# A change to a kernel

A Trainium2 kernel in raw Bass. Each change is traced through the code before it is run; then its result is given, and at the end why.

## The inputs

From the reference program:

~~~python
kernel_name = 'mk_vit_tower_d1_tok_img1024_r4_1ed54f'
~~~

The reference program's inputs, by name, type and shape:

~~~text
x: float32 [64, 3, 224, 224]
L0_tok_W: float32 [768, 256]
L0_attn_in_w: float32 [256, 256]
L0_attn_in_b: float32 [256]
L0_attn_mod_w1: float32 [256, 1024]
L0_attn_mod_b1: float32 [1024]
L0_attn_mod_w2: float32 [1024, 256]
L0_attn_mod_b2: float32 [256]
L0_attn_kernel: float32 [256, 64]
L0_attn_out_w: float32 [256, 256]
L0_attn_out_b: float32 [256]
L0_ffn_base_W: float32 [256, 256]
L0_ffn_base_b: float32 [256]
L0_ffn_shared_A: float32 [16, 256]
L0_ffn_shared_B: float32 [256, 16]
L0_ffn_routed_A: float32 [6, 16, 256]
L0_ffn_routed_B: float32 [6, 256, 16]
L0_ffn_router_W: float32 [6, 256]
L0_ffn_router_b: float32 [6]
~~~

## The kernel

This version passes the check below. Parts that the changes do not touch are left out, as marked.

~~~python
from collections import namedtuple
from contextlib import ExitStack
import numpy as np
import concourse.bass as bass
from concourse import mybir
F32 = mybir.dt.float32
F32R = mybir.dt.float32r
I32 = mybir.dt.int32
ACT = mybir.ActivationFunctionType
ALU = mybir.AluOpType
AX_X = mybir.AxisListType.X
P = 128
IMAGES, CHANNELS, SIDE, PATCH = 64, 3, 224, 16
GRID = SIDE // PATCH
N_TOK = GRID * GRID
FLAT = CHANNELS * PATCH * PATCH
DIM = 256
HID = 1024
TAPS = 64
EXPERTS, RANK = 6, 16
# ... lines 21 to 25 left out
PAIR = 2
GROUPS = IMAGES // PAIR
GT = PAIR * N_TOK
KT = FLAT // P
DH = DIM // P
HC = HID // P
# ... lines 32 to 34 left out
BANK = 512
TILE = 128
TILES = 3
N_TILES = IMAGES * N_TOK // TILE
ROUNDS = GROUPS + 1
H_SLOTS = 12
# ... lines 41 to 47 stand in the diff
EXP2_POLY = (0.0001546734499, 0.001340038947, 0.009618036033,
             0.05550327361, 0.2402265108, 0.6931472066)
LN_STEPS = 16
# ... lines 51 to 53 left out
IN, UP, TURN_GATED, OUT, DOWN = (0, 1), (2, 3, 4, 5, 6, 8, 9, 10), 7, 11, (12, 13)
USES = 14
QUAD = 4
QUADS = (tuple(range(N_TILES - 2 * QUAD, N_TILES - QUAD)), tuple(range(N_TILES - QUAD, N_TILES)))
# ... lines 58 to 64 stand in the diff
    done = 0
    while done < n:
        at = (start + done) % ring
        length = min(n - done, ring - at)
        yield done, at, length
# ... lines 70 to 76 stand in the diff
    with ctx:
        def sb(name, shape, dt=F32):
            return ctx.enter_context(nc.sbuf_tensor(name, shape, dt))
        def sem(name):
            return ctx.enter_context(nc.semaphore(name))
        def pair(name, shape):
            return sb(name + "_h", shape, F32R), sb(name + "_l", shape, F32R)
        tokw_h, tokw_l = pair("tokw", [P, KT, DIM])
        inw_h, inw_l = pair("inw", [P, DH, DIM])
# ... lines 86 to 93 left out
        ident = sb("ident", [P, P])
        rank_thr = sb("rank_thr", [P, TILES * EXPERTS * EXPERTS])
        router_bias = sb("router_bias", [P, TILES * EXPERTS])
        out_bias = sb("out_bias", [P, DIM])
        biases = sb("biases", [P, 2 * DH + HC])
# ... lines 99 to 101 left out
        patches = sb("patches", [P, KT, TILES * TILE])
        patches_h, patches_l = pair("patches", [P, KT, TILES * TILE])
        h_sb = sb("h_sb", [P, H_SLOTS, DIM])
        norm1 = sb("norm1", [P, TILES, DIM])
        norm2 = sb("norm2", [P, TILES, DIM])
        x1_h, x1_l = pair("x1", [P, DH, X1_RING])
# ... lines 108 to 118 left out
        bn = sb("bn", [P, 2, TILES, 6])
        mean_var = sb("mean_var", [P, 2, TILES, 2])
        ln_tmp = sb("ln_tmp", [P, 15, 2, TILES])
# ... lines 122 to 159 left out
        rotating = ctx.enter_context(nc.psum_tensor("rotating", [P, 3, BANK], F32))
        turn = ctx.enter_context(nc.psum_tensor("turn", [P, 2, BANK], F32))
        rows_ps = ctx.enter_context(nc.psum_tensor("rows_ps", [P, 3, BANK], F32))
        rows_flat = rows_ps[:, :, :].rearrange("p b n -> p (b n)")
        def bank(i, use):
            return rotating[:, (USES * i + use) % 3]
# ... lines 166 to 170 left out
        quad_base = ((rotating[:, 0], rows_ps[:, 0]), (turn[:, 0], turn[:, 1]))
# ... lines 172 to 183 stand in the diff
        patches_in = sem("patches_in")
# ... lines 185 to 191 left out
        tok_w_hi = sem("tok_w_hi")
        weight_hi = sem("weight_hi")
# ... lines 194 to 200 stand in the diff
        base_sum = sem("base_sum")
        pe_embed = sem("pe_embed")
        pe_turn_x1 = sem("pe_turn_x1")
        pe_in = sem("pe_in")
# ... lines 205 to 214 left out
        act_patches_hi = sem("act_patches_hi")
        act_norm1 = sem("act_norm1")
# ... lines 217 to 231 left out
        act_x1_hi = sem("act_x1_hi")
# ... lines 233 to 240 left out
        dve_h = sem("dve_h")
        dve_first_h = sem("dve_first_h")
        dve_ln = sem("dve_ln")
        dve_norm2 = sem("dve_norm2")
        dve_x1_lo = sem("dve_x1_lo")
# ... lines 246 to 262 left out
        blocks = lambda w: w.rearrange("(k p) n -> p k n", p=P)
        flat_prod = prod[:, :, :].rearrange("p a n -> p (a n)")
        flat_spec = spec_y[:, :, :].rearrange("p a n -> p (a n)")
        flat_mod = modulated[:, :, :, :].rearrange("p m a t -> p (m a t)")
        flat_fold = folded[:, :, :, :, :].rearrange("p m x a t -> p (m x a t)")
        flat_proj = x_proj[:, :, :].rearrange("p m t -> p (m t)")
# ... lines 269 to 283 stand in the diff
        half = HID // 2
        splits = {
# ... lines 286 to 295 left out
            "out_w": [(blocks(out_w), place(flat_spec, 0, DH, DIM), outw_h[:, :, :], outw_l[:, :, :])],
# ... lines 297 to 304 stand in the diff
            def weight(n):
                for src, waiting, hi, lo in splits[n]:
                    sp.dma_start(waiting, src).then_inc(weight_in[n], 16)
# ... lines 308 to 346 stand in the diff
                if i + 2 < ROUNDS:
                    load_patches(i + 2)
                else:
                    sp.wait_ge(pool_patches_lo, KT * (ROUNDS - 2))
                    sp.dma_start(quad_thr, quad_rank_thr_d).then_inc(quad_consts, 16)
# ... lines 352 to 360 left out
            sp.wait_ge(result_out, 16 * (GROUPS - 2 + 3))
        @block.gpsimd
        def _(pool):
            def split_lo(n):
                pool.wait_ge(weight_hi, ORDER.index(n) + 1)
# ... lines 366 to 375 stand in the diff
                pool.tensor_tensor(gelu_l[:, 2 * j:2 * j + 2, :], gelu[:, 2 * j:2 * j + 2, :],
# ... lines 377 to 397 left out
            pool.memset(gated_h[ROUTED:ROUTED + 1, :].bitcast(F32), 1.0).then_inc(ones_row, 1)
# ... lines 399 to 414 stand in the diff
                        pool.wait_ge(gate_done, tail + 1)
# ... lines 416 to 433 left out
        def _(act):
            def split_hi(n):
                act.wait_ge(weight_in[n], 32 if n == "dft" else 16 * len(splits[n]))
                if n == "base":
                    act.wait_ge(base_sum, DH)
# ... lines 439 to 457 stand in the diff
                for off, at, n in ring_spans(tiles[0] * TILE, len(tiles) * TILE, X1_RING):
                    ins = act.activation(x1_h[:, :, at:at + n], turn[:, :, off:off + n], ACT.Copy)
                ins.then_inc(act_x1_hi, 1)
            def project(g):
                for m in range(DH):
                    act.wait_ge(pe_in, DH * g + m + 1)
                    if m == 0:
# ... lines 465 to 477 stand in the diff
                    act.wait_ge(gelu_lo_late, 2 * (g - 1) + k // 2 - 1)
                act.activation(gelu[:, k, :], bank(g + 1, UP[k])[:, 0:GT], ACT.Gelu,
                               bias=b1_bias[:, k:k + 1]).then_inc(act_gelu, 1)
            def gelu_hi(g, j):
                act.wait_ge(act_gelu, HC * g + 2 * j + 2)
                act.activation(gelu_h[:, 2 * j:2 * j + 2, :], gelu[:, 2 * j:2 * j + 2, :], ACT.Copy)\
                    .then_inc(act_gelu_hi, 1)
# ... lines 485 to 503 left out
            def last_fold_hi():
                for x in range(2):
                    act.wait_ge(pe_turn_fold, GROUPS + 1)
                    act.activation(fold_h[:, x, :], turn[0:NF, x, :], ACT.Copy).then_inc(act_fold_hi, 1)
            def last_y_hi():
                off, at, n = next(ring_spans((GROUPS - 1) * GT, GT, Y_RING))
                for m in range(DH):
                    act.wait_ge(dve_y, DH * (GROUPS - 1) + m + 1)
# ... lines 512 to 518 stand in the diff
                                         scale=ln_tmp[:, 0, t // 2, t % 2:t % 2 + 1])
# ... lines 520 to 537 left out
            def gated_hi(d, ps):
                n = len(output_tiles(d)) * TILE
                act.wait_ge(pe_turn_gated, d + 1)
# ... lines 541 to 579 stand in the diff
                gelu_hi(mid, 1)
# ... lines 581 to 583 left out
# ... lines 584 to 597 stand in the diff
# ... lines 598 to 626 left out
# ... lines 627 to 638 stand in the diff
                for k in range(KT):
                    dve.wait_ge(act_patches_hi, KT + k + 1)
                    dve.tensor_tensor(second_l[:, k, :], second_wait[:, k, :], second_h[:, k, :].bitcast(F32),
                                      ALU.subtract).then_inc(dve_first_lo, 1)
            def split_inw():
                dve.wait_ge(weight_hi, ORDER.index("in_w") + 1)
                for src, waiting, hi, lo in splits["in_w"]:
                    dve.tensor_tensor(lo, waiting, hi.bitcast(F32), ALU.subtract).then_inc(inw_lo, 1)
            def base_sums():
# ... lines 648 to 676 stand in the diff
                    slot = tiles[1] % H_SLOTS
                    dve.tensor_tensor(h_sb[:, slot:slot + 2, :],
# ... lines 679 to 695 stand in the diff
                for t, j in enumerate(output_tiles(d)):
                    ins = dve.bn_stats(bn[:, which, t, :], h_sb[:, j % H_SLOTS, :])
                return ins
            def layer_norm_scales(e, stats, norms, n, meanwhile=None):
# ... lines 700 to 737 left out
            def normalise(d, norm, which):
                for t, j in enumerate(output_tiles(d)):
# ... lines 740 to 745 stand in the diff
                for off, at, n in ring_spans(tiles[0] * TILE, len(tiles) * TILE, X1_RING):
                    ins = dve.tensor_tensor(x1_l[:, :, at:at + n], turn[:, :, off:off + n],
                                            x1_h[:, :, at:at + n].bitcast(F32), ALU.subtract)
                ins.then_inc(dve_x1_lo, 1)
# ... lines 750 to 829 left out
            def modulate(g, m):
                dve.wait_ge(pe_w2, DH * g + m + 1)
                dve.wait_ge(act_in, DH * g + m + 1)
                if g > 0:
# ... lines 834 to 840 stand in the diff
            def fold_lo(g):
                dve.wait_ge(act_fold_hi, g + 1)
                dve.tensor_tensor(fold_l[:, :, :], turn[0:NF, :, :], fold_h[:, :, :].bitcast(F32),
                                  ALU.subtract).then_inc(dve_fold_lo, 1)
# ... lines 845 to 893 left out
            def last_fold():
                dve.wait_ge(dve_mod, DH * (GROUPS - 1) + 2)
                fwd = modulated[:, 1, :, 1:NF]
                back = modulated[:, 1, :, N_TOK - 1:N_TOK - NF:-1]
                dve.tensor_tensor(folded[:, 1, 0, :, 1:NF], fwd, back, ALU.add)
                dve.tensor_copy(folded[:, 1, 0, :, 0:1], modulated[:, 1, :, 0:1])
                dve.tensor_tensor(folded[:, 1, 1, :, 1:NF], fwd, back, ALU.subtract).then_inc(dve_last_fold, 1)
# ... lines 901 to 931 left out
# ... lines 932 to 938 stand in the diff
                                            ln_tmp[:, 1, t // 2, t % 2:t % 2 + 1], ALU.mult, ALU.add)
# ... lines 940 to 967 left out
            def finish(d, rows):
                tiles = output_tiles(d)
                slot, n = tiles[0] % H_SLOTS, len(tiles)
                dve.wait_ge(pe_ffn, d + 1)
                hs = h_sb[:, slot, :]
                dve.tensor_tensor(hs, rows[:, 0, 0:DIM], hs, ALU.add).then_inc(dve_first_row, 1)
                hs = h_sb[:, slot + 1:slot + n, :]
                dve.tensor_tensor(hs, rows[:, 1:n, 0:DIM], hs, ALU.add).then_inc(dve_result, 1)
            dve.memset(y_h[:, 0, 0:BANK].bitcast(F32), 1.0).then_inc(clock_ones, 1)
# ... lines 977 to 991 stand in the diff
# ... lines 992 to 1008 left out
# ... lines 1009 to 1020 stand in the diff
                x1_lo(i + 1)
# ... lines 1022 to 1040 left out
            quad_mixer(0, 0, 0)
# ... lines 1042 to 1048 stand in the diff
            spectrum_of_y(last)
# ... lines 1050 to 1053 left out
            quad_mixer(1, 1, 0)
# ... lines 1055 to 1061 stand in the diff
            quad_gate(1)
# ... lines 1063 to 1065 left out
        def _(pe):
            def mm3(ps, w_h, w_l, x_h, x_l, first, last, onto_read=False):
                pe.matmul(ps, w_h, x_h, start=first, stop=False, skip_group_check=onto_read)
                pe.matmul(ps, w_h, x_l, start=False, stop=False, skip_group_check=onto_read)
                return pe.matmul(ps, w_l, x_h, start=False, stop=last, skip_group_check=onto_read)
            def embed_block(ps, high, low, t, k):
# ... lines 1072 to 1107 stand in the diff
                for m in range(DH):
                    for t in range(len(output_tiles(d))):
                        ins = pe.transpose(ps[:, m, t * TILE:(t + 1) * TILE], norm[:, t, m * P:(m + 1) * P],
# ... lines 1111 to 1135 stand in the diff
                    ins = mm3(bank(g + 1, UP[k])[:, 0:GT], w1_h[:, c, k * P:(k + 1) * P],
                              w1_l[:, c, k * P:(k + 1) * P], x1_h[:, c, x1], x1_l[:, c, x1], c == 0, c == DH - 1)
# ... lines 1138 to 1144 stand in the diff
                    elif m == 0 and c in (4, 6):
# ... lines 1146 to 1251 left out
            def keep_clock(ps, n, row=w1_h[:, 0, 0:BANK]):
                for _ in range(n):
                    pe.matmul(ps[:, 0:BANK], row[:, 0:P], row, start=True, stop=True)
# ... lines 1255 to 1283 left out
            def mixer_tiles(d, two, one):
                tiles = output_tiles(d)
                mixer_out(tiles[0], two[:, 0:DIM])
                mixer_out(tiles[1], two[:, DIM:2 * DIM]).then_inc(pe_out, 1)
                if len(tiles) == 3:
# ... lines 1289 to 1318 stand in the diff
                if in_range(mid - 1):
# ... lines 1320 to 1326 left out
                mlp_up(mid, 2)
# ... lines 1328 to 1333 stand in the diff
                    turn_gated(tail, bank(i, TURN_GATED))
# ... lines 1335 to 1341 left out
# ... lines 1342 to 1356 stand in the diff
                    mixer_tiles(back, rows_ps[:, 2], bank(i, OUT)[:, 0:DIM])
# ... lines 1358 to 1437 left out
    earlier = np.tril(np.ones((EXPERTS, EXPERTS)), -1) * -TINY
# ... lines 1439 to 1450 left out
def kernel(**inputs):
    import concourse.bacc as bacc
    from concourse.bass_utils import run_bass_kernel_spmd
# ... lines 1454 to 1469 stand in the diff
        "w2": a[pre + "attn_mod_w2"],
# ... lines 1471 to 1492 left out
~~~

## The check

Each version is built for the chip and then run in the instruction-level simulator with its race detector on. The run must end, and the outputs must be finite and agree with the reference within bounds. A version can fail by a data race, a semaphore race, a deadlock, NaN or inf, wrong values, a read of memory that it has not written, or a refusal by the build. The simulator fills memory that was never written with NaN and refuses most reads of bytes that still belong to an earlier tile. The race detector takes semaphore waits and drains, with what follows from them, as order. Queue order serves between TensorE's matmuls and transposes, except in the row-tile case below; on another engine it does not order a compute instruction's write after an earlier compute instruction's read, whatever the distance. It also counts as data races, when nothing orders them, two engines on one PSUM bank and 32-partition quadrant, reads included; two matmuls from different row tiles of one tiling mode into one bank and quadrant; and two Pool instructions in which different Q7 cores both read or both write the same 16 partitions, the cores being counted from each operand's start partition. A wait on an engine's compute instruction covers its earlier compute instructions. Most reads of SBUF or PSUM bytes last written under another tensor's name are refused, padding included.

## Change 1, to the kernel above

~~~diff
--- before.py
+++ after.py
@@ -41,7 +41,7 @@
 X1_RING = 2 * GT
 Y_TILES = 5
 Y_RING = Y_TILES * TILE
-CHUNK = 2
+CHUNKS = ((0, 1), (1, 2), (2, 4), (4, 6))
 RSQRT_MAGIC, RSQRT_K1, RSQRT_K2 = 1595932665.0, 0.703952253, 2.38924456
 TINY = 1.1754944e-38
 LOG2_E, ROUND, LEAST_EXP, EXP_BIAS, EXP_UNIT = 1.4426950408889634, 1.5 * 2.0 ** 23, -87.0, 127.0, 2.0 ** 23
@@ -58,7 +58,7 @@
 GateRoom = namedtuple("GateRoom", "n wide small cmp thr bias gated")
 TURN_AT = 5
 def intake_tiles(r):
-    return ((0, 1, 2), (3, 4))[r] if r < 2 else (3 * r - 1, 3 * r, 3 * r + 1)
+    return {0: (0, 1, 2, 3), 2: (4, 5, 6, 7)}[r] if r < 3 else (3 * r - 1, 3 * r, 3 * r + 1)
 def output_tiles(d):
     return tuple(range(3 * d, min(3 * d + 3, N_TILES)))
 def ring_spans(start, n, ring):
@@ -70,7 +70,7 @@
         done += length
 def in_range(g):
     return 0 <= g < GROUPS
-def tower_program(nc: bass.Bass, x_first, x_second, x_rest, tok_w, in_w, w1, w2, taps_t, out_w, base_wt,
+def tower_program(nc: bass.Bass, x_first, x_second, x_third, x_fourth, x_rest, tok_w, in_w, w1, w2, taps_t, out_w, base_wt,
                   shared_a, shared_bt, route_w, routed_bt, biases_d, out_bias_d, router_bias_d, quad_router_bias_d, ident_d,
                   cos_fwd_d, sin_fwd_d, cos_inv_d, sin_inv_d, cos_tap_d, sin_tap_d, rank_thr_d, quad_rank_thr_d, out):
     ctx = ExitStack()
@@ -172,12 +172,15 @@
         quad_turned = ((rotating[0:ROUTED, 2, 0:BANK // 2], rotating[0:ROUTED, 2, BANK // 2:BANK]),
                        (rows_ps[0:ROUTED, 1, 0:BANK // 2], rotating[0:ROUTED, 1, 0:BANK // 2]))
         inverted = turn[:, :, :].rearrange("p m (i x t) -> p m i x t", i=PAIR, x=2)
-        tok_w_in = [sem(f"tok_w_in{n}") for n in range(KT // CHUNK)]
-        first_in = [sem(f"first_in{n}") for n in range(KT // CHUNK)]
+        tok_w_in = [sem(f"tok_w_in{n}") for n in range(len(CHUNKS))]
+        first_in = [sem(f"first_in{n}") for n in range(len(CHUNKS))]
         second_in = sem("second_in")
+        third_in = sem("third_in")
         weight_in = {n: sem(n + "_in") for n in ("in_w", "w1", "w2", "dft", "route", "out_w", "routedb", "base")}
         ident_in = sem("ident_in")
         setup_in = sem("setup_in")
+        shared_in = sem("shared_in")
+        biases_in = sem("biases_in")
         out_bias_in = sem("out_bias_in")
         const_in = sem("const_in")
         quad_consts = sem("quad_consts")
@@ -194,7 +197,10 @@
         tok_w_lo = sem("tok_w_lo")
         weight_lo = sem("weight_lo")
         inw_lo = sem("inw_lo")
+        w1_lo = sem("w1_lo")
+        w2_hi = sem("w2_hi")
         w2_lo = sem("w2_lo")
+        dve_first_norm = sem("dve_first_norm")
         dve_first_lo = sem("dve_first_lo")
         setup_mm = sem("setup_mm")
         spectrum_ready = sem("spectrum_ready")
@@ -269,15 +275,23 @@
         flat_gelu = gelu[:, :, :].rearrange("p k t -> p (k t)")
         flat_norm2 = norm2[:, :, :].rearrange("p t d -> p (t d)")
         place = lambda a, start, k, n: a[:, start:start + k * n].rearrange("p (k n) -> p k n", k=k)
-        tokw_wait = [place(flat_prod, 0, CHUNK, DIM), place(flat_prod, CHUNK * DIM, CHUNK, DIM),
-                     place(flat_spec, 0, CHUNK, DIM)]
+        tokw_wait = [place(flat_prod, a * DIM, b - a, DIM) if b <= 4 else place(flat_spec, (a - 4) * DIM, b - a, DIM)
+                     for a, b in CHUNKS]
+        tokw_f = [flat_prod[:, k * DIM:(k + 1) * DIM] if k < 4 else flat_spec[:, (k - 4) * DIM:(k - 3) * DIM]
+                  for k in range(KT)]
         second_wait = h_sb[:, H_SLOTS - KT:H_SLOTS, :]
         second_h = gelu_h[:, :, :].rearrange("p k t -> p (k t)")[:, 0:KT * DIM].rearrange("p (k t) -> p k t", k=KT)
         second_l = gelu_l[:, :, :].rearrange("p k t -> p (k t)")[:, 0:KT * DIM].rearrange("p (k t) -> p k t", k=KT)
         taps = flat_gelu[0:TAPS, HID:HID + DIM]
         tap_mats = flat_gelu[0:TAPS, HID + DIM:HID + DIM + 2 * NF].rearrange("p (c f) -> p c f", c=2)
-        shared_a_sb = flat_fold[0:RANK, 2 * DIM:3 * DIM]
-        shared_bt_sb = flat_proj[0:RANK, 2 * DIM:3 * DIM]
+        third = place(flat_gelu, HID + 5 * DIM, KT, TILE)
+        shared_a_sb = h_sb[0:RANK, 4, :]
+        shared_bt_sb = h_sb[0:RANK, 5, :]
+        first_rows = [rows_flat[:, 0:DIM], rows_flat[:, DIM:2 * DIM], rows_flat[:, 2 * DIM:3 * DIM],
+                      rotating[:, 0, 0:DIM]]
+        next_rows = [rows_ps[:, 2, 0:DIM], rows_ps[:, 2, DIM:2 * DIM], rows_flat[:, 0:DIM], rows_flat[:, DIM:2 * DIM]]
+        def norm1_of(r, t):
+            return norm1[:, t, :] if t < TILES else flat_proj[:, 2 * DIM:3 * DIM] if r == 0 else norm2[:, 0, :]
         dft_wait = flat_mod[0:NF, 2 * DIM:2 * DIM + 2 * NF].rearrange("p (c f) -> p c f", c=2)
         base_wait = place(flat_prod, 0, DH, DIM)
         w1_v, w2_v = blocks(w1), blocks(w2)
@@ -297,8 +311,9 @@
             "routedb": [(routed_bt, flat_prod[0:ROUTED + 1, 2 * DIM:3 * DIM], routedb_h[:, :], routedb_l[:, :])],
             "base": [(blocks(base_wt), base_wait, wide_h[:, :, 0:DIM], wide_l[:, :, 0:DIM])],
         }
-        ORDER = list(splits)
-        SETUP_LOADS, CONST_LOADS = 5, 5
+        ORDER = [n for n in splits if n != "w2"]
+        LATER = ORDER[2:]
+        SETUP_LOADS, SHARED_LOADS, CONST_LOADS = 3, 2, 4
         block = ctx.enter_context(nc.Block())
         @block.sync
         def _(sp):
@@ -308,39 +323,41 @@
             def load_patches(r):
                 if r == 2:
                     sp.wait_ge(dve_first_lo, KT)
+                    sp.dma_start(patches[:, :, 0:2 * TILE], x_fourth).then_inc(patches_in, 16)
                 else:
                     sp.wait_ge(pool_patches_lo, KT * (r - 2))
-                sp.dma_start(patches[:, :, :], x_rest[r - 2]).then_inc(patches_in, 16)
+                    sp.dma_start(patches[:, :, :], x_rest[r - 3]).then_inc(patches_in, 16)
             def store(d):
                 tiles = output_tiles(d)
                 sp.wait_ge(dve_result, d + 1)
                 slot = tiles[0] % H_SLOTS
                 sp.dma_start(out_v[:, tiles[0]:tiles[-1] + 1, :], h_sb[:, slot:slot + len(tiles), :])\
                     .then_inc(result_out, 16)
-            for n in range(KT // CHUNK):
-                ks = slice(n * CHUNK, (n + 1) * CHUNK)
-                sp.dma_start(tokw_wait[n], blocks(tok_w)[:, ks, :]).then_inc(tok_w_in[n], 16)
-                sp.dma_start(patches[:, ks, :], x_first[:, ks, :]).then_inc(first_in[n], 16)
+            for n, (a, b) in enumerate(CHUNKS):
+                sp.dma_start(tokw_wait[n], blocks(tok_w)[:, a:b, :]).then_inc(tok_w_in[n], 16)
+                sp.dma_start(patches[:, a:b, :], x_first[:, a:b, :]).then_inc(first_in[n], 16)
             sp.dma_start(second_wait, x_second).then_inc(second_in, 16)
-            sp.dma_start(ident[:, :], ident_d).then_inc(ident_in, 16)
-            sp.dma_start(out_bias[:, :], out_bias_d).then_inc(out_bias_in, 16)
             weight("in_w")
+            sp.dma_start(third, x_third).then_inc(third_in, 16)
             sp.dma_start(taps, taps_t).then_inc(setup_in, 16)
             sp.dma_start(tap_mats[:, 0, :], cos_tap_d).then_inc(setup_in, 16)
             sp.dma_start(tap_mats[:, 1, :], sin_tap_d).then_inc(setup_in, 16)
-            sp.dma_start(shared_a_sb, shared_a).then_inc(setup_in, 16)
-            sp.dma_start(shared_bt_sb, shared_bt).then_inc(setup_in, 16)
+            sp.dma_start(ident[:, :], ident_d).then_inc(ident_in, 16)
             weight("w1")
+            sp.dma_start(out_bias[:, :], out_bias_d).then_inc(out_bias_in, 16)
             load_patches(2)
+            sp.dma_start(biases[:, :], biases_d).then_inc(biases_in, 16)
             weight("w2")
-            sp.dma_start(biases[:, :], biases_d).then_inc(const_in, 16)
+            sp.dma_start(shared_a_sb, shared_a).then_inc(shared_in, 16)
+            sp.dma_start(shared_bt_sb, shared_bt).then_inc(shared_in, 16)
             sp.dma_start(inverse[:, 0, :], cos_inv_d).then_inc(const_in, 16)
             sp.dma_start(inverse[:, 1, :], sin_inv_d).then_inc(const_in, 16)
             sp.dma_start(rank_thr[:, :], rank_thr_d).then_inc(const_in, 16)
             sp.dma_start(router_bias[:, :], router_bias_d).then_inc(const_in, 16)
             sp.dma_start(dft_wait[:, 0, :], cos_fwd_d).then_inc(weight_in["dft"], 16)
             sp.dma_start(dft_wait[:, 1, :], sin_fwd_d).then_inc(weight_in["dft"], 16)
-            sp.wait_ge(tok_w_lo, KT // CHUNK)
+            sp.wait_ge(tok_w_lo, len(CHUNKS))
+            sp.wait_ge(pe_embed, 4)
             for n in ("route", "out_w", "routedb", "base"):
                 weight(n)
             for i in range(1, GROUPS):
@@ -366,10 +383,15 @@
                 for src, waiting, hi, lo in splits[n]:
                     ins = pool.tensor_tensor(lo, waiting, hi.bitcast(F32), ALU.subtract)
                 ins.then_inc(weight_lo, 1)
+            def split_w1():
+                pool.wait_ge(weight_hi, ORDER.index("w1") + 1)
+                for src, waiting, hi, lo in splits["w1"]:
+                    pool.tensor_tensor(lo, waiting, hi.bitcast(F32), ALU.subtract).then_inc(w1_lo, 1)
             def patches_lo(r, ks):
+                n = 2 * TILE if r == 2 else TILES * TILE
                 for k in ks:
                     pool.wait_ge(act_patches_hi, KT * r + k + 1)
-                    pool.tensor_tensor(patches_l[:, k, :], patches[:, k, :], patches_h[:, k, :].bitcast(F32),
+                    pool.tensor_tensor(patches_l[:, k, 0:n], patches[:, k, 0:n], patches_h[:, k, 0:n].bitcast(F32),
                                        ALU.subtract).then_inc(pool_patches_lo, 1)
             def gelu_lo(g, j):
                 pool.wait_ge(act_gelu_hi, 4 * g + j + 1)
@@ -399,16 +421,15 @@
             pool.memset(gated_l[ROUTED:ROUTED + 1, :].bitcast(F32), 0.0).then_inc(ones_row, 1)
             pool.wait_ge(ones_row, 2)
             pool.memset(gate_small[:, 0, :], 0.0).then_inc(table_zero, 1)
-            pool.wait_ge(dve_ln, 2 * LN_STEPS)
-            split_lo("w1")
+            pool.wait_ge(dve_ln, LN_STEPS)
+            split_w1()
             patches_lo(2, range(KT))
-            pool.wait_ge(setup_mm, 2 + DH)
-            pool.wait_ge(weight_lo, 1)
+            pool.wait_ge(w1_lo, len(splits["w1"]))
             pool.memset(folded[:, :, :, :, :], 0.0).then_inc(pad_zero, 1)
             for i in range(1, GROUPS):
                 mid, tail = i - 1, i - 3
                 if i == 1:
-                    for n in ORDER[3:]:
+                    for n in LATER:
                         split_lo(n)
                 else:
                     if in_range(tail):
@@ -439,19 +460,36 @@
                 for src, waiting, hi, lo in splits[n]:
                     ins = act.activation(hi, waiting, ACT.Copy)
                 ins.then_inc(weight_hi, 1)
-            def patches_hi(r):
+            def split_w2_hi(pieces):
+                act.wait_ge(weight_in["w2"], 16 * len(splits["w2"]))
+                for n in pieces:
+                    src, waiting, hi, lo = splits["w2"][n]
+                    act.activation(hi, waiting, ACT.Copy).then_inc(w2_hi, 1)
+            def patches_hi(r, ks=range(KT)):
                 act.wait_ge(patches_in, 16 * (r - 1))
-                act.wait_ge(pe_embed, 2 * r)
-                for k in range(KT):
-                    act.activation(patches_h[:, k, :], patches[:, k, :], ACT.Copy).then_inc(act_patches_hi, 1)
-            def normalise(r, e):
-                act.wait_ge(dve_ln, LN_STEPS * (e + 1))
-                which = 1 if r == 1 else 0
+                act.wait_ge(pe_embed, 2 if r == 2 else 2 * r)
+                n = 2 * TILE if r == 2 else TILES * TILE
+                for k in ks:
+                    act.activation(patches_h[:, k, 0:n], patches[:, k, 0:n], ACT.Copy).then_inc(act_patches_hi, 1)
+            def first_normalise():
+                act.wait_ge(dve_ln, LN_STEPS)
+                for t in range(2):
+                    act.activation(norm1[:, t, :], first_rows[t], ACT.Identity, bias=ln_tmp[:, 1, 0, t:t + 1],
+                                   scale=ln_tmp[:, 0, 0, t:t + 1]).then_inc(act_norm1, 1)
+            def normalise(r):
+                act.wait_ge(dve_ln, LN_STEPS * r)
                 for t in range(len(intake_tiles(r))):
-                    ps = (rotating[:, 0] if r == 1 else rows_flat)[:, t * DIM:(t + 1) * DIM]
-                    ins = act.activation(norm1[:, t, :], ps, ACT.Identity, bias=ln_tmp[:, 1, which, t:t + 1],
-                                         scale=ln_tmp[:, 0, which, t:t + 1])
+                    if r == 2:
+                        ps, which, at = next_rows[t], t // 2, t % 2
+                    else:
+                        ps, which, at = rows_flat[:, t * DIM:(t + 1) * DIM], 0, t
+                    ins = act.activation(norm1_of(r, t), ps, ACT.Identity, bias=ln_tmp[:, 1, which, at:at + 1],
+                                         scale=ln_tmp[:, 0, which, at:at + 1])
                 ins.then_inc(act_norm1, 1)
+            def first_x1_hi():
+                for m in range(DH):
+                    act.wait_ge(pe_turn_x1, m + 1)
+                    act.activation(x1_h[:, m, 0:BANK], turn[:, m, :], ACT.Copy).then_inc(act_x1_hi, 1)
             def x1_hi(r):
                 tiles = intake_tiles(r)
                 act.wait_ge(pe_turn_x1, r + 1)
@@ -465,13 +503,13 @@
                         if g > 0:
                             act.wait_ge(dve_mod, DH * g)
                         else:
-                            act.wait_ge(const_in, 16 * CONST_LOADS)
+                            act.wait_ge(biases_in, 16)
                     act.activation(x_proj[:, m, :], bank(g + 1, IN[m])[:, 0:GT], ACT.Identity,
                                    bias=in_bias[:, m:m + 1]).then_inc(act_in, 1)
             def gelu_tile(g, k):
                 act.wait_ge(pe_w1, HC * g + k + 1)
-                if g == 0 and k == 0:
-                    act.wait_ge(w2_lo, 1)
+                if g == 0 and k == 3:
+                    act.wait_ge(w2_lo, len(splits["w2"]))
                 if g > 0 and k in (0, 2):
                     act.wait_ge(gelu_lo_early, 2 * (g - 1) + k // 2 + 1)
                 elif g > 0 and k in (4, 6):
@@ -512,7 +550,7 @@
                     act.activation(y_h[:, m, at:at + n], y[:, m].rearrange("p i t -> p (i t)")[:, off:off + n],
                                    ACT.Copy).then_inc(act_y_hi, 1)
             def quad_normalise(q, ts):
-                act.wait_ge(dve_ln, LN_STEPS * (GROUPS + q + 2))
+                act.wait_ge(dve_ln, LN_STEPS * (GROUPS + q + 1))
                 for t in ts:
                     ins = act.activation(quad_norm(t), h_sb[:, QUADS[q][t] % H_SLOTS, :], ACT.Identity,
                                          bias=ln_tmp[:, 1, t // 2, t % 2:t % 2 + 1],
@@ -541,39 +579,42 @@
                 act.activation(gated_h[0:ROUTED, 0:n], ps[0:ROUTED, 0:n], ACT.Copy).then_inc(act_gated_hi, 1)
             act.wait_ge(table_zero, 1)
             act.activation(gate_small[:, 1, :], gate_small[:, 0, :], ACT.Gelu)
-            for n in range(KT // CHUNK):
-                ks = slice(n * CHUNK, (n + 1) * CHUNK)
+            for n, (a, b) in enumerate(CHUNKS):
                 act.wait_ge(tok_w_in[n], 16)
-                act.activation(tokw_h[:, ks, :], tokw_wait[n], ACT.Copy).then_inc(tok_w_hi, 1)
+                act.activation(tokw_h[:, a:b, :], tokw_wait[n], ACT.Copy).then_inc(tok_w_hi, 1)
                 act.wait_ge(first_in[n], 16)
-                for k in range(n * CHUNK, (n + 1) * CHUNK):
+                for k in range(a, b):
                     act.activation(patches_h[:, k, :], patches[:, k, :], ACT.Copy).then_inc(act_patches_hi, 1)
             act.wait_ge(second_in, 16)
             for k in range(KT):
                 act.activation(second_h[:, k, :], second_wait[:, k, :], ACT.Copy).then_inc(act_patches_hi, 1)
             split_hi("in_w")
             split_hi("w1")
-            normalise(0, 0)
-            x1_hi(0)
-            normalise(1, 1)
-            x1_hi(1)
+            first_normalise()
+            first_x1_hi()
             act.wait_ge(setup_mm, 2)
             for img in range(PAIR):
                 ins = act.activation(spec_k[:, :, img * DIM:(img + 1) * DIM],
                                      rotating[0:NF, 1, :].rearrange("p (c n) -> p c n", c=2), ACT.Copy)
             ins.then_inc(spectrum_ready, 1)
-            split_hi("w2")
-            patches_hi(2)
+            split_w2_hi((0,))
             for i in range(1, GROUPS):
                 mid, back, tail = i - 1, i - 2, i - 3
                 project(mid)
                 if in_range(back):
                     fold_hi(back)
+                if i == 1:
+                    split_w2_hi((1, 2))
                 gelu_tile(mid, 0)
                 gelu_tile(mid, 1)
-                gelu_hi(mid, 0)
+                if i == 1:
+                    patches_hi(2)
+                else:
+                    gelu_hi(mid, 0)
                 gelu_tile(mid, 2)
                 gelu_tile(mid, 3)
+                if i == 1:
+                    gelu_hi(mid, 0)
                 gelu_tile(mid, 4)
                 if in_range(tail):
                     gated_hi(tail, bank(i, TURN_GATED))
@@ -584,14 +625,14 @@
                 gelu_tile(mid, 7)
                 gelu_hi(mid, 3)
                 if i == 1:
-                    for n in ORDER[3:]:
+                    for n in LATER:
                         split_hi(n)
                 if in_range(back):
                     y_sine(back)
                     y_hi(back)
                 if i + 2 < ROUNDS:
                     patches_hi(i + 2)
-                normalise(i + 1, i + 1)
+                normalise(i + 1)
                 x1_hi(i + 1)
                 if in_range(back):
                     x2_hi(back, rows_ps, x2_h)
@@ -627,12 +668,11 @@
         @block.vector
         def _(dve):
             def first_rounds_lo():
-                for n in range(KT // CHUNK):
-                    ks = slice(n * CHUNK, (n + 1) * CHUNK)
+                for n, (a, b) in enumerate(CHUNKS):
                     dve.wait_ge(tok_w_hi, n + 1)
-                    dve.tensor_tensor(tokw_l[:, ks, :], tokw_wait[n], tokw_h[:, ks, :].bitcast(F32),
+                    dve.tensor_tensor(tokw_l[:, a:b, :], tokw_wait[n], tokw_h[:, a:b, :].bitcast(F32),
                                       ALU.subtract).then_inc(tok_w_lo, 1)
-                    for k in range(n * CHUNK, (n + 1) * CHUNK):
+                    for k in range(a, b):
                         dve.wait_ge(act_patches_hi, k + 1)
                         dve.tensor_tensor(patches_l[:, k, :], patches[:, k, :], patches_h[:, k, :].bitcast(F32),
                                           ALU.subtract).then_inc(dve_first_lo, 1)
@@ -648,29 +688,30 @@
                 dve.wait_ge(setup_mm, 2 + DH)
                 dve.wait_ge(weight_in["base"], 16)
                 for k in range(DH):
-                    dve.tensor_tensor(base_wait[:, k, :], rows_ps[:, 2, k * DIM:(k + 1) * DIM], base_wait[:, k, :],
+                    dve.tensor_tensor(base_wait[:, k, :], rows_ps[:, 1, k * DIM:(k + 1) * DIM], base_wait[:, k, :],
                                       ALU.add).then_inc(base_sum, 1)
             def split_w2():
-                dve.wait_ge(weight_hi, ORDER.index("w2") + 1)
-                for src, waiting, hi, lo in splits["w2"]:
-                    ins = dve.tensor_tensor(lo, waiting, hi.bitcast(F32), ALU.subtract)
-                ins.then_inc(w2_lo, 1)
+                for n, (src, waiting, hi, lo) in enumerate(splits["w2"]):
+                    dve.wait_ge(w2_hi, n + 1)
+                    dve.tensor_tensor(lo, waiting, hi.bitcast(F32), ALU.subtract).then_inc(w2_lo, 1)
             def bias_rows(n):
                 return out_bias[:, :].rearrange("p (t d) -> p t d", t=1).broadcast_to([P, n, DIM])
+            def keep_first_h(ts):
+                dve.wait_ge(out_bias_in, 16)
+                for t in ts:
+                    if t < 2:
+                        dve.wait_ge(act_norm1, 2)
+                    dve.tensor_tensor(h_sb[:, t, :], first_rows[t], out_bias[:, :], ALU.add).then_inc(dve_first_h, 1)
             def keep_h(r):
                 tiles = intake_tiles(r)
                 if r >= 4:
                     dve.wait_ge(result_out, 16 * (r - 3))
-                if r == 0:
-                    dve.wait_ge(out_bias_in, 16)
-                    dve.wait_ge(act_norm1, 1)
-                    dve.tensor_tensor(h_sb[:, 0:3, :], rows_flat[:, 0:3 * DIM].rearrange("p (t d) -> p t d", t=3),
-                                      bias_rows(3), ALU.add).then_inc(dve_first_h, 1)
-                elif r == 1:
-                    dve.wait_ge(out_bias_in, 16)
-                    dve.wait_ge(act_norm1, 2)
-                    dve.tensor_tensor(h_sb[:, 3:5, :], rotating[:, 0].rearrange("p (t d) -> p t d", t=2),
-                                      bias_rows(2), ALU.add).then_inc(dve_first_h, 1)
+                if r == 2:
+                    for n in range(2):
+                        slot = tiles[2 * n]
+                        ps = rows_ps[:, 2 if n == 0 else 0, :].rearrange("p (t d) -> p t d", t=2)
+                        ins = dve.tensor_tensor(h_sb[:, slot:slot + 2, :], ps, bias_rows(2), ALU.add)
+                    ins.then_inc(dve_h, 1)
                 else:
                     slot = tiles[0] % H_SLOTS
                     dve.tensor_tensor(h_sb[:, slot, :], rows_flat[:, 0:DIM], out_bias[:, :], ALU.add)
@@ -679,17 +720,17 @@
                                       rows_flat[:, DIM:3 * DIM].rearrange("p (t d) -> p t d", t=2),
                                       bias_rows(2), ALU.add).then_inc(dve_h, 1)
             def stats1(r):
-                for t in range(len(intake_tiles(r))):
-                    if r == 0:
-                        dve.wait_ge(pe_embed, 2)
-                        ps = rows_flat[:, t * DIM:(t + 1) * DIM]
-                    elif r == 1:
-                        dve.wait_ge(pe_embed, 4)
-                        ps = rotating[:, 0, t * DIM:(t + 1) * DIM]
-                    else:
-                        dve.wait_ge(pe_embed, 2 * r + (2 if t == 2 else 1))
-                        ps = rows_flat[:, t * DIM:(t + 1) * DIM]
-                    ins = dve.bn_stats(bn[:, 1 if r == 1 else 0, t, :], ps)
+                if r in (0, 2):
+                    for t in range(2 * 2):
+                        if r == 0:
+                            dve.wait_ge(pe_embed, 2 if t < 3 else 3)
+                        else:
+                            dve.wait_ge(pe_embed, 4 if t < 2 else 6)
+                        ins = dve.bn_stats(bn[:, t // 2, t % 2, :], (first_rows if r == 0 else next_rows)[t])
+                    return ins
+                for t in range(TILES):
+                    dve.wait_ge(pe_embed, 2 * r + (2 if t == 2 else 1))
+                    ins = dve.bn_stats(bn[:, 0, t, :], rows_flat[:, t * DIM:(t + 1) * DIM])
                 return ins
             def stats2(d, which):
                 dve.wait_ge(dve_h2, 2 * d + 2)
@@ -740,6 +781,16 @@
                     ins = dve.tensor_scalar(norm[:, t, :], h_sb[:, j % H_SLOTS, :], ln_tmp[:, 0, which, t:t + 1],
                                             ln_tmp[:, 1, which, t:t + 1], ALU.mult, ALU.add)
                 ins.then_inc(dve_norm2, 1)
+            def first_normalise():
+                dve.wait_ge(dve_ln, LN_STEPS)
+                for t in (2, 3):
+                    dve.tensor_scalar(norm1_of(0, t), first_rows[t], ln_tmp[:, 0, 1, t - 2:t - 1],
+                                      ln_tmp[:, 1, 1, t - 2:t - 1], ALU.mult, ALU.add).then_inc(dve_first_norm, 1)
+            def first_x1_lo():
+                for m in range(DH):
+                    dve.wait_ge(act_x1_hi, m + 1)
+                    dve.tensor_tensor(x1_l[:, m, 0:BANK], turn[:, m, :], x1_h[:, m, 0:BANK].bitcast(F32),
+                                      ALU.subtract).then_inc(dve_x1_lo, 1)
             def x1_lo(r):
                 tiles = intake_tiles(r)
                 dve.wait_ge(act_x1_hi, r + 1)
@@ -834,7 +885,7 @@
                     dve.wait_ge(pool_fold, DH * (g - 1) + m + 1)
                 elif m == 0:
                     dve.wait_ge(const_in, 16 * CONST_LOADS)
-                    dve.wait_ge(weight_lo, len(ORDER) - 2)
+                    dve.wait_ge(weight_lo, len(LATER))
                 dve.scalar_tensor_tensor(out=modulated[:, m, :, :].rearrange("p a t -> p (a t)"),
                                          in0=bank(g + 1, DOWN[m])[:, 0:GT], scalar=b2_bias[:, m:m + 1],
                                          in1=x_proj[:, m, :], op0=ALU.add, op1=ALU.mult).then_inc(dve_mod, 1)
@@ -932,7 +983,7 @@
             def quad_normalise(q, ts):
                 if q > 0:
                     dve.wait_ge(pe_quad_turn, DH * q)
-                dve.wait_ge(dve_ln, LN_STEPS * (GROUPS + q + 2))
+                dve.wait_ge(dve_ln, LN_STEPS * (GROUPS + q + 1))
                 for t in ts:
                     ins = dve.tensor_scalar(quad_norm(t), h_sb[:, QUADS[q][t] % H_SLOTS, :],
                                             ln_tmp[:, 0, t // 2, t % 2:t % 2 + 1],
@@ -977,15 +1028,12 @@
             first_rounds_lo()
             split_inw()
             stats = stats1(0)
-            layer_norm_scales(0, stats, slice(0, 1), 3)
-            stats = stats1(1)
-            layer_norm_scales(1, stats, slice(1, 2), 2)
-            x1_lo(0)
-            keep_h(1)
-            x1_lo(1)
-            keep_h(0)
+            layer_norm_scales(0, stats, slice(0, 2), 2)
+            first_normalise()
+            keep_first_h((3, 0))
+            first_x1_lo()
+            keep_first_h((1, 2))
             split_w2()
-            base_sums()
             for i in range(1, GROUPS):
                 mid, back, tail = i - 1, i - 2, i - 3
                 if in_range(back):
@@ -1009,12 +1057,17 @@
                 if in_range(back):
                     whole_y(back)
                     y_lo(back)
+                if i == 1:
+                    base_sums()
                 stats = stats1(i + 1)
                 keep_h(i + 1)
                 if in_range(back):
                     add_mixer(back, rows_ps[:, 2], bank(i, OUT)[:, 0:DIM])
                     stats = stats2(back, 1)
-                layer_norm_scales(i + 1, stats, slice(0, 2 if in_range(back) else 1), 3)
+                if in_range(back):
+                    layer_norm_scales(i, stats, slice(0, 2), TILES)
+                else:
+                    layer_norm_scales(i, stats, slice(0, 2), 2)
                 if in_range(back):
                     normalise(back, norm2, 1)
                 modulate(mid, 0)
@@ -1042,7 +1095,7 @@
             quad_mixer(0, 1, 1)
             quad_stats(0, 0, 0)
             stats = quad_stats(0, 1, 1)
-            layer_norm_scales(GROUPS + 1, stats, slice(0, 2), 2, meanwhile=lambda: (modulate(last, 1), last_fold()))
+            layer_norm_scales(GROUPS, stats, slice(0, 2), 2, meanwhile=lambda: (modulate(last, 1), last_fold()))
             quad_normalise(0, (0, 1))
             last_fold_lo()
             last_products()
@@ -1055,7 +1108,7 @@
             quad_stats(1, 1, 0)
             quad_mixer(1, 0, 1)
             stats = quad_stats(1, 0, 1)
-            layer_norm_scales(GROUPS + 2, stats, slice(0, 2), 2)
+            layer_norm_scales(GROUPS + 1, stats, slice(0, 2), 2)
             quad_normalise(1, (0, 1, 2))
             quad_finish(0)
             quad_logits(1)
@@ -1072,36 +1125,45 @@
                 toks = slice(t * TILE, (t + 1) * TILE)
                 return mm3(ps, high[:, k, toks], low[:, k, toks], tokw_h[:, k, :], tokw_l[:, k, :],
                            k == 0, k == KT - 1)
-            def first_block(ps, high, low, t, k):
+            def first_block(ps, high, low, t, k, clear):
                 toks = slice(t * TILE, (t + 1) * TILE)
-                return mm3(ps[:, t * DIM:(t + 1) * DIM], high[:, k, toks], low[:, k, toks], tokw_h[:, k, :],
-                           tokw_l[:, k, :], k == 0 and t % 2 == 0, k == KT - 1, onto_read=True)
-            def first_round():
+                return mm3(ps, high[:, k, toks], low[:, k, toks], tokw_h[:, k, :], tokw_l[:, k, :], clear,
+                           k == KT - 1, onto_read=True)
+            def first_tiles():
                 for k in range(KT):
-                    pe.wait_ge(tok_w_lo, k // CHUNK + 1)
+                    pe.wait_ge(tok_w_lo, next(n for n, (a, b) in enumerate(CHUNKS) if k < b) + 1)
                     pe.wait_ge(dve_first_lo, k + 1)
                     for t in range(3):
-                        ins = first_block(rows_flat, patches_h, patches_l, t, k)
+                        ins = first_block(first_rows[t], patches_h, patches_l, t, k, k == 0 and t != 1)
                 ins.then_inc(pe_embed, 2)
-            def second_round():
+            def second_tile(n, ps):
                 for k in range(KT):
                     pe.wait_ge(dve_first_lo, KT + k + 1)
-                    for t in range(2):
-                        ins = first_block(rotating[:, 0], second_h, second_l, t, k)
-                ins.then_inc(pe_embed, 2)
+                    ins = first_block(ps, second_h, second_l, n, k, k == 0)
+                return ins
+            def third_tile(ks):
+                for k in ks:
+                    ins = pe.matmul(next_rows[1], third[:, k, :], tokw_f[k], start=False, stop=k == KT - 1,
+                                    skip_group_check=True)
+                return ins
             def embed(r, t):
                 pe.wait_ge(pool_patches_lo, KT * (r - 1))
                 for k in range(KT):
                     ins = embed_block(rows_flat[:, t * DIM:(t + 1) * DIM], patches_h, patches_l, t, k)
                 if t > 0:
-                    ins.then_inc(pe_embed, 1)
+                    ins.then_inc(pe_embed, 2 if r == 2 else 1)
             def turn_x1(r):
-                pe.wait_ge(act_norm1, r + 1)
+                if r == 0:
+                    pe.wait_ge(dve_first_norm, 2)
+                    pe.wait_ge(act_norm1, 2)
+                else:
+                    pe.wait_ge(act_norm1, r + 1)
                 for m in range(DH):
                     for t in range(len(intake_tiles(r))):
-                        ins = pe.transpose(turn[:, m, t * TILE:(t + 1) * TILE], norm1[:, t, m * P:(m + 1) * P],
+                        ins = pe.transpose(turn[:, m, t * TILE:(t + 1) * TILE], norm1_of(r, t)[:, m * P:(m + 1) * P],
                                            ident[:, :])
-                ins.then_inc(pe_turn_x1, 1)
+                    if r == 0 or m == DH - 1:
+                        ins.then_inc(pe_turn_x1, 1)
             def turn_x2(d, ps, norm):
                 if d < GROUPS:
                     pe.wait_ge(dve_norm2, d + 1)
@@ -1111,25 +1173,35 @@
                                            ident[:, :])
                     ins.then_inc(pe_turn_x2, 1)
             def spectrum_products():
-                pe.wait_ge(setup_in, 16 * SETUP_LOADS)
                 for c in range(2):
                     pe.matmul(rotating[0:NF, 1, c * DIM:(c + 1) * DIM], tap_mats[:, c, :], taps, start=True, stop=True)\
                         .then_inc(setup_mm, 1)
             def shared_products():
+                pe.wait_ge(shared_in, 16 * SHARED_LOADS)
                 for k in range(DH):
-                    pe.matmul(rows_ps[:, 2, k * DIM:(k + 1) * DIM], shared_a_sb[:, k * P:(k + 1) * P],
+                    pe.matmul(rows_ps[:, 1, k * DIM:(k + 1) * DIM], shared_a_sb[:, k * P:(k + 1) * P],
                               shared_bt_sb, start=True, stop=True).then_inc(setup_mm, 1)
             def project(g):
                 x1 = slice((g % 2) * GT, (g % 2) * GT + GT)
                 pe.wait_ge(dve_x1_lo, g + 2)
                 for m in range(DH):
-                    if m == 1 and g > 0:
+                    if m == 1:
                         pe.wait_ge(dve_mod, DH * g - 1)
                     for c in range(DH):
                         ins = mm3(bank(g + 1, IN[m])[:, 0:GT], inw_h[:, c, m * P:(m + 1) * P],
                                   inw_l[:, c, m * P:(m + 1) * P], x1_h[:, c, x1], x1_l[:, c, x1],
                                   c == 0, c == DH - 1)
                     ins.then_inc(pe_in, 1)
+            def first_project():
+                x1 = slice(0, GT)
+                for c in range(DH):
+                    pe.wait_ge(dve_x1_lo, c + 1)
+                    for m in range(DH):
+                        ins = mm3(bank(1, IN[m])[:, 0:GT], inw_h[:, c, m * P:(m + 1) * P],
+                                  inw_l[:, c, m * P:(m + 1) * P], x1_h[:, c, x1], x1_l[:, c, x1],
+                                  c == 0, c == DH - 1)
+                        if c == DH - 1:
+                            ins.then_inc(pe_in, 1)
             def mlp_up(g, k):
                 x1 = slice((g % 2) * GT, (g % 2) * GT + GT)
                 for c in range(DH):
@@ -1138,7 +1210,7 @@
                 ins.then_inc(pe_w1, 1)
             def mlp_down(g, m, cs):
                 if g == 0 and m == 0:
-                    pe.wait_ge(w2_lo, 1)
+                    pe.wait_ge(w2_lo, len(splits["w2"]))
                 for c in cs:
                     if m == 0 and c in (0, 2):
                         pe.wait_ge(gelu_lo_early, 2 * g + c // 2 + 1)
@@ -1289,30 +1361,30 @@
                     mixer_out(tiles[2], one).then_inc(pe_out, 1)
             ones = y_h[:, 0, 0:BANK]
             pe.wait_ge(clock_ones, 1)
-            keep_clock(rotating[:, 2], 9, ones)
-            first_round()
-            second_round()
+            keep_clock(rotating[:, 2], 7, ones)
+            first_tiles()
+            second_tile(0, first_rows[3]).then_inc(pe_embed, 1)
+            second_tile(1, next_rows[0])
+            pe.wait_ge(setup_in, 16 * SETUP_LOADS)
             spectrum_products()
-            keep_clock(rotating[:, 2], 2, ones)
+            pe.wait_ge(third_in, 16)
+            third_tile((0, 1))
             pe.wait_ge(ident_in, 16)
             turn_x1(0)
-            shared_products()
-            keep_clock(rotating[:, 2], 3, ones)
-            pe.wait_ge(dve_x1_lo, 1)
-            turn_x1(1)
-            keep_clock(rotating[:, 2], 4, ones)
+            third_tile(range(2, KT)).then_inc(pe_embed, 1)
             for i in range(1, GROUPS):
                 mid, back, tail = i - 1, i - 2, i - 3
                 if i == 1:
                     pe.wait_ge(inw_lo, 1)
                     pe.wait_ge(dve_first_h, 1)
-                project(mid)
-                if i == 1:
-                    pe.wait_ge(weight_lo, 1)
+                    first_project()
+                    pe.wait_ge(w1_lo, 2)
                     pe.wait_ge(spectrum_ready, 1)
+                else:
+                    project(mid)
                 if in_range(back):
                     if back == 0:
-                        pe.wait_ge(weight_lo, len(ORDER) - 2)
+                        pe.wait_ge(weight_lo, len(LATER))
                     turn_fold(back)
                 if in_range(tail):
                     base_route(tail, rows_ps, x2_h, x2_l)
@@ -1328,6 +1400,8 @@
                 pe.wait_ge(act_gelu, HC * mid + 1)
                 mlp_up(mid, 3)
                 pe.wait_ge(act_gelu, HC * mid + 2)
+                if i == 1:
+                    pe.wait_ge(w1_lo, 3)
                 mlp_up(mid, 4)
                 pe.wait_ge(act_gelu, HC * mid + 3)
                 if in_range(tail):
@@ -1342,15 +1416,18 @@
                 if in_range(tail):
                     pe.wait_ge(dve_first_row, tail + 1)
                 if i == 1:
+                    pe.wait_ge(dve_first_h, 4)
+                    shared_products()
+                if i == 2:
                     pe.wait_ge(base_sum, DH)
-                    pe.wait_ge(dve_first_h, 2)
                 embed(i + 1, 0)
                 if in_range(back):
                     inverse_dft(back)
                 embed(i + 1, 1)
                 if in_range(tail):
                     pe.wait_ge(dve_result, tail + 1)
-                embed(i + 1, 2)
+                if i > 1:
+                    embed(i + 1, 2)
                 pe.wait_ge(act_gelu, HC * mid + 6)
                 if in_range(back):
                     pe.wait_ge(dve_y_lo, DH * back + DH)
@@ -1454,16 +1531,17 @@
     a = {k: np.asarray(v) for k, v in inputs.items()}
     x = a["x"].reshape(IMAGES, CHANNELS, GRID, PATCH, GRID, PATCH).transpose(0, 1, 3, 5, 2, 4)
     x = x.reshape(IMAGES * N_TOK, KT, P)
-    def intake(r):
-        tiles = intake_tiles(r)
+    def intake(tiles):
         return x[tiles[0] * TILE:(tiles[-1] + 1) * TILE].transpose(2, 1, 0)
     consts = shape_constants()
     pre = "L0_"
     columns = [a[pre + k].reshape(-1, P) for k in ("attn_in_b", "attn_mod_b2", "attn_mod_b1")]
     arrays = {
-        "x_first": intake(0),
-        "x_second": intake(1),
-        "x_rest": np.stack([intake(r) for r in range(2, ROUNDS)]),
+        "x_first": intake(range(0, 3)),
+        "x_second": intake(range(3, 5)),
+        "x_third": intake(range(5, 6)),
+        "x_fourth": intake(range(6, 8)),
+        "x_rest": np.stack([intake(intake_tiles(r)) for r in range(3, ROUNDS)]),
         "tok_w": a[pre + "tok_W"],
         "in_w": a[pre + "attn_in_w"],
         "w1": a[pre + "attn_mod_w1"],
~~~

### Trace

1. Inventory, by hunk.
- `CHUNKS` replaces `CHUNK`; `intake_tiles` becomes round 0 = tiles 0-3, round 2 = tiles 4-7, with no round 1. Two new DRAM inputs.
- New semaphores `third_in`, `shared_in`, `biases_in`, `w1_lo`, `w2_hi`, `dve_first_norm`.
- Staging: `tokw_f`, `third` (flat_gelu 2304:3072), `shared_*` into h_sb slots 4, 5; `first_rows`, `next_rows`, `norm1_of`.
- `ORDER` without w2, `LATER`, load counts 3/2/4; SP queue reordered.
- Pool: `split_w1`, narrower `patches_lo(2)`. ACT: `split_w2_hi`, `first_normalise`, `first_x1_hi`, moved waits and calls.
- DVE: `keep_first_h`, four-tile statistics, `base_sums` moved to i=1 and to rows bank 1, LN epochs renumbered.
- PE: `first_tiles`, `second_tile`, `third_tile`, `first_project`, `shared_products` moved. Host arrays.

2. `pe_embed`. `first_tiles` gives 2, `second_tile(0,...)` 3, `third_tile(range(2, KT))` 4, `embed(2,1)` adds 2 for 6, and each later round adds 2. `stats1(2)` waits for 4 and 6; `stats1(3)` for 7 and 8; `patches_hi(3)` for 6. All are met. At the last round, 32, the waits are 65 and 66, and the count reaches 66.

3. LN epochs. e=0, then e=i for i=1..31, then 32 and 33. `normalise(r)` waits for 16*r with r=i+1, which e=i completes. `quad_normalise` waits for 16*(33+q), which e=32+q completes. Pool's `LN_STEPS` wait is met by e=0.

4. x1. `first_x1_hi` and `first_x1_lo` add 2 each, as the two former rounds did. Round 2 waits for `act_x1_hi` 3, and `project(1)` for `dve_x1_lo` 3. Round 2 starts at token 512 in a ring of 784: spans 512:784 and 0:240. Group 1 needs tokens 392..783, which survive. Four tiles fill 512 columns of one `turn` bank exactly. `act_norm1` is 2 after the start, then 3 at `turn_x1(2)`.

5. PSUM at the start. `first_rows` lie in rows banks 0, 0, 1 and rotating 0. In `first_tiles` the clear is `k == 0 and t != 1`, so tile 1 follows tile 0's clear of bank 0 without a second clear. ACT reads bank 0 while DVE reads rows bank 1 and rotating 0. `keep_first_h((3, 0))` takes tile 3 first, then waits for `act_norm1` 2 before bank 0. No shared bank.

6. `third_tile` has `start=False` throughout; does it add to stale data? `second_tile(1, next_rows[0])` clears at k=0. The Trainium skill's PSUM page says such a clear covers the whole 2 KiB bank on the written quadrants, so columns 256:512 have clear bits and the first write overwrites. Nothing clears rows bank 2 between the two parts: the spectrum goes to rotating 1 and the transposes to `turn`. Both operands are F32 in SBUF, a legal pair.

7. Who still holds `tokw_f` when prod and spec are reloaded? SP waits for `tok_w_lo` 4 and `pe_embed` 4 before route, out_w, routedb and base. The latter is incremented by the last reader. The first PE read follows `tok_w_lo`, hence ACT's wait on the DMA. Closed.

8. `third` ends at 3072 of 3136 and overlaps gelu tiles 5-7. ACT writes those after `pe_w1` waits, and PE issued `third_tile` earlier. Taps at 1024:1478 overlap gelu tiles 2-3, and ACT has waited for `setup_mm` 2. The w1 and w2 waiting places are in left-out lines, so whether tiles 0-2 are free of w2, and tiles 0-2 of w1's third piece, cannot be read. The new waits (2 pieces for k<4, 3 for k>=4) fit pieces of c=0 whole, then two halves of c=1; the k==3 wait fits a w2 piece beyond taps.

9. h_sb. `shared_*` DMAs write slots 4, 5; `keep_first_h` writes 0-3; `second_wait` is 6-11. `keep_h(2)` overwrites 4-7 only after `pe_embed` 6, which PE reaches after `shared_products`. For slots 6 and 7, DVE's own earlier reads are ordered through `dve_first_lo`, PE and `pe_embed`.

10. `norm1_of(0,3)` is flat_proj 512:768. DVE writes it, PE waits for `dve_first_norm` 2, and ACT's `project(0)` overwrites it after `pe_in`. `norm1_of(2,3)` is norm2[:, 0], written by ACT after its `w2_lo` wait, read by `turn_x1(2)`. DVE rewrites it at i=2, after `x1_lo(2)` has waited through ACT on that transpose.

11. Rotating banks for g=0: IN gives (14+0)%3=2 and 15%3=0; UP[0] gives 1. `first_project` writes bank 0 after `dve_first_h` 1, which is tile 3's last read. UP[0] follows `spectrum_ready`. `shared_products` writes rows bank 1 after `dve_first_h` 4; `embed(2)` stays in bank 0, while `base_sums` reads bank 1. PE waits for `base_sum` at i=2 before bank 1 is reused.

12. Could DVE's `keep_h(2)` and ACT's `normalise(2)` meet in rows bank 2? The loop calls `keep_h(i + 1)` before `layer_norm_scales(i, ...)`, and ACT waits for the latter's last step, so the reads are ordered.

13. Deadlock at i=1. ACT splits `LATER` after gelu tile 7 and waits there for `base_sum`. That needs `shared_products`, which PE issues before its `act_gelu` 6 wait, with no need of `LATER`. Pool runs `split_w1`, `patches_lo(2)`, then `split_lo(LATER)`; `patches_hi(2)` comes between ACT's gelu tiles 1 and 2, so `embed(2)` is fed. DVE's `split_w2` needs ACT's `project(0)`, which needs `dve_first_h` 1 and `dve_x1_lo` 2, both issued earlier. No cycle.

14. Counts. `ORDER` has 7 names and `LATER` 5; Pool's `weight_lo` reaches 5, and both changed waits use 5. Constant loads are 4, setup 3, shared 2. b2's bias reaches DVE through `act_in` after ACT's `biases_in` wait. `patches_in` is 16 for r=2 and 32 for r=3; `x_rest` has 30 entries, the last index being 32-3=29. `KT * (ROUNDS - 2)` is still the total of `pool_patches_lo`.

15. Weighing. No fault is found in the printed lines. The riskiest new access is the uncleared accumulation in `third_tile`, closed by the `k == 0` start of `second_tile(1, next_rows[0])`. The residual risk is staging overlap in left-out lines. A pass is expected.

Verdict before the run: it passes the check (chance of passing: 77 in 100).

### Result

The version passed the check. It also gave the right result on a Trainium2 chip.

## Why change 1 passed

A near version failed with a data race:

~~~text
PsumBankConflict: PSUM bank conflict (core 0): DVE READ(rows_ps) and the earlier Activation READ(rows_ps) both use PSUM bank 5, partitions 0-31, and nothing orders them: the earlier instruction is Activation instruction #23 and engine DVE is only synchronized with Activation instructions through #22.
Prior Instruction I-1097 : ACT Activation out=[dt.float32@norm1_set+256:[[768, 128], [1, 256]]] in=[dt.float32@rows_ps_set+256:[[1536, 128], [1, 256]], dt.float32@ln_tmp_set+7:[[90, 128], [1, 1]], dt.float32@ln_tmp_set+1:[[90, 128], [1, 1]], 0] func=ActivationFunctionType.Identity  update:S[act_norm1]++1
[cut]
~~~

From that version to this one:

~~~diff
--- before.py
+++ after.py
@@ -701,5 +701,5 @@
                 for t in ts:
                     if t < 2:
-                        dve.wait_ge(act_norm1, t + 1)
+                        dve.wait_ge(act_norm1, 2)
                     dve.tensor_tensor(h_sb[:, t, :], first_rows[t], out_bias[:, :], ALU.add).then_inc(dve_first_h, 1)
             def keep_h(r):
~~~

The tightest place is rows bank 0 at the start, which holds tiles 0 and 1 as `first_rows[0]` and `first_rows[1]`. ACT reads them one after the other in `first_normalise`, each with `.then_inc(act_norm1, 1)`, and DVE reads the same bank in `keep_first_h`. The code keeps them apart with `dve.wait_ge(act_norm1, 2)`: `keep_first_h` reads the bank only after both ACT reads.

The near version waited for `t + 1`. For t = 0 that is 1, so DVE could read tile 0 while ACT still read tile 1. The message shows this: the prior instruction is an ACT Identity from `rows_ps_set+256` into `norm1_set+256`, with scalars at `ln_tmp_set+7` and `+1`, which is t = 1. DVE was synchronised only through Activation instruction #22, and the read was #23. The columns differ, but the rule goes by bank and 32-partition quadrant, reads included; the check states it, and the Trainium skill's PSUM page measures it for ScalarE and VectorE reads.

Tile 3, taken first by `keep_first_h((3, 0))`, lies in rotating bank 0 and needs no such wait.

The trace in hindsight. The forecast was right. Step 5 decided it: DVE "waits for `act_norm1` 2 before bank 0", the very line that the near version lacks, although step 15 ranked `third_tile` as the riskier access.

Step 8 is not false but left open: it says that the overlap with the w1 and w2 waiting places "cannot be read", and that the new waits fit is only a guess resting on left-out lines. For w1's third piece it should have asked about gelu tile 3 as well, since ACT writes that tile without a wait for `w1_lo` 3. The pass settles that doubt for the simulator, and the chip gave the right result. Step 6's uncleared accumulation is settled as well.

The counts hold on recounting: `pe_embed` 2, 3, 4, 6 and 66 at the end; `LATER` 5 names; last `x_rest` index 29; LN epochs up to 33.

To carry over. When one PSUM bank holds several tiles in the same 32-partition quadrants that one engine reads in separate instructions, check that a second engine's next access to those quadrants of that bank, whatever the columns, waits for the last of those reads, not for the read of its own tile.
